# A change to a kernel

A Trainium2 kernel in Tile for eight cores. Each change is traced through the code before it is run; then its result is given, and at the end why.

## The inputs

From the reference program:

~~~python
kernel_name = 'mk_decoder_postln_d1_seqx_r4_2f5556'
~~~

The reference program's inputs, by name, type and shape, before any split over the cores:

~~~text
x: bfloat16 [8, 256, 512]
ctx_1024: bfloat16 [8, 256, 256]
fside_BxSx2_0: bfloat16 [8, 256, 2]
L0_attn_Wq: bfloat16 [2048, 512]
L0_attn_bq: bfloat16 [2048]
L0_attn_Wk: bfloat16 [512, 512]
L0_attn_bk: bfloat16 [512]
L0_attn_Wv: bfloat16 [512, 512]
L0_attn_bv: bfloat16 [512]
L0_attn_Wo: bfloat16 [512, 2048]
L0_xattn_Wq: bfloat16 [512, 512]
L0_xattn_Wkv: bfloat16 [256, 1024]
L0_xattn_Wout: bfloat16 [512, 512]
L0_xattn_bout: bfloat16 [512]
L0_ffn_gate_w: bfloat16 [16, 512]
L0_ffn_expert_bias: bfloat16 [16]
L0_ffn_w_gate: bfloat16 [16, 256, 512]
L0_ffn_w_up: bfloat16 [16, 256, 512]
L0_ffn_w_down: bfloat16 [16, 512, 256]
L0_ffn_sw_gate: bfloat16 [256, 512]
L0_ffn_sw_up: bfloat16 [256, 512]
L0_ffn_sw_down: bfloat16 [512, 256]
~~~

## The kernel

This version passes the check below.

~~~python
import numpy as np
import concourse.bass as bass
from concourse import mybir
from concourse.masks import make_identity
from concourse.replica_groups import get_cc_xor_peer_info
AF = mybir.ActivationFunctionType
ALU = mybir.AluOpType
BF = mybir.dt.bfloat16
F16 = mybir.dt.float16
F32 = mybir.dt.float32
PSUM = bass.MemoryType.PSUM
P = 128
ALL = ("core_a", "core_b", "hbm")
TWO_PI = float(2 * np.pi)
MAGIC = 12582912.0
SAFE = 70.0
def input_shard_spec():
    return {
        "x": (ALL, None, None),
        "ctx_1024": (ALL, None, None),
        "fside_BxSx2_0": (ALL, None, None),
    }
def _consts():
    p = np.arange(P)
    j = p % 16
    t = np.zeros((P, 16), np.float32)
    t[:, 0] = 10000.0 ** (-((j % 8) // 2) / 4.0)
    t[:, 1] = np.where(p % 2 == 0, -1.0, 1.0)
    t[:, 2] = ((p // 16) % 2 == 0).astype(np.float32)
    t[:, 3] = ((p // 16) % 2 == 1).astype(np.float32)
    t[:, 4] = -0.5
    t[p, 8 + p // 16] = 1.0
    return t
def _onehot():
    t = np.zeros((16, 16, P), np.float16)
    for e in range(16):
        t[e, e, :] = 1.0
    return t.reshape(16, 16 * P)
def kernel(tc, ins, outs):
    nc = tc.nc
    te, ve, se, ge, sp = nc.tensor, nc.vector, nc.scalar, nc.gpsimd, nc.sync
    ET = mybir.EngineType
    with (
        tc.tile_pool(name="w", bufs=1) as w,
        tc.tile_pool(name="wk2", bufs=2) as wk2,
        tc.tile_pool(name="wk3", bufs=3) as wk3,
        tc.tile_pool(name="hp", bufs=8) as hp,
        tc.tile_pool(name="hq", bufs=4) as hq,
        tc.tile_pool(name="ew", bufs=11) as ewp,
        tc.tile_pool(name="t2", bufs=11) as t2p,
        tc.tile_pool(name="b8", bufs=3) as b8p,
        tc.tile_pool(name="ps", bufs=2, space=PSUM) as ps,
    ):
        def ew(shape):
            return ewp.tile(shape, BF, name="ew", tag="ew")
        def t2(shape, dt):
            return t2p.tile(shape, dt, name="t2", tag="t2")
        def b8(shape, dt):
            return b8p.tile(shape, dt, name="b8", tag="b8")
        def psA(shape, dt=F32):
            return ps.tile(shape, dt, name="A", tag="A", bufs=2)
        def psB(shape, dt=F32):
            return ps.tile(shape, dt, name="B", tag="B", bufs=4)
        pos = w.tile([P, 2, 2], BF, name="pos")
        se.dma_start(out=pos[:], in_=ins["fside_BxSx2_0"][0].rearrange("(t p) a -> p t a", p=P))
        cst = w.tile([P, 16], F32, name="cst")
        se.dma_start(out=cst[:], in_=nc.inline_tensor(_consts(), name="cst_tab")[:, :])
        xT = t2([P, 4, 256], BF)
        sp.dma_start_transpose(out=xT[:], in_=ins["x"][0])
        brow = w.tile([1, 1536], BF, name="brow")
        se.dma_start(out=brow[:, 0:512], in_=ins["L0_attn_bk"][:].unsqueeze(0))
        se.dma_start(out=brow[:, 512:1024], in_=ins["L0_attn_bv"][:].unsqueeze(0))
        se.dma_start(out=brow[:, 1024:1536], in_=ins["L0_xattn_bout"][:].unsqueeze(0))
        bqn = w.tile([16, 128], BF, name="bqn")
        se.dma_start(out=bqn[:], in_=ins["L0_attn_bq"][:].rearrange("(h d) -> h d", h=16))
        wkvT = ew([P, 2, 4, 512])
        sp.dma_start_transpose(out=wkvT[:, 0], in_=ins["L0_attn_Wk"][:, :])
        sp.dma_start_transpose(out=wkvT[:, 1], in_=ins["L0_attn_Wv"][:, :])
        wqT = [ew([P, 2, 4, 512]) for i in range(2)]
        for i in range(4):
            sp.dma_start_transpose(out=wqT[i // 2][:, i % 2], in_=ins["L0_attn_Wq"][i * 512:(i + 1) * 512, :])
        woT = [ew([P, 8, 512]) for i in range(2)]
        for i in range(4):
            sp.dma_start_transpose(out=woT[i // 2][:, (i % 2) * 4:(i % 2) * 4 + 4, :], in_=ins["L0_attn_Wo"][:, i * 512:(i + 1) * 512])
        ctxT = w.tile([P, 2, 256], BF, name="ctxT")
        sp.dma_start_transpose(out=ctxT[:], in_=ins["ctx_1024"][0])
        wx = ew([P, 4096])
        wkv = wx[:, 0:2048].rearrange("p (a f) -> p a f", a=2)
        sp.dma_start(out=wkv, in_=ins["L0_xattn_Wkv"][:, :].rearrange("(a p) f -> p a f", p=P))
        xwq = wx[:, 2048:4096].rearrange("p (a f) -> p a f", a=4)
        sp.dma_start(out=xwq, in_=ins["L0_xattn_Wq"][:, :].rearrange("(a p) f -> p a f", p=P))
        wy = ew([P, 4096])
        wout = wy[:, 0:2048].rearrange("p (a f) -> p a f", a=4)
        sp.dma_start(out=wout, in_=ins["L0_xattn_Wout"][:, :].rearrange("(a p) f -> p a f", p=P))
        xwS = wy[:, 2048:4096].rearrange("p (a f) -> p a f", a=4)
        gwT = w.tile([P, 4, 16], BF, name="gwT")
        sp.dma_start_transpose(out=gwT[:], in_=ins["L0_ffn_gate_w"][:, :])
        ebias = w.tile([P, 16], BF, name="ebias")
        sp.dma_start(out=ebias[:], in_=ins["L0_ffn_expert_bias"][:].unsqueeze(0).to_broadcast([P, 16]))
        oh = w.tile([16, 16, P], F16, name="oh")
        sp.dma_start(out=oh[:].rearrange("p a b -> p (a b)"), in_=nc.inline_tensor(_onehot(), name="oh_tab")[:, :])
        swg = w.tile([P, 4, 256], BF, name="swg")
        swu = w.tile([P, 4, 256], BF, name="swu")
        swd = w.tile([P, 2, 512], BF, name="swd")
        sp.dma_start_transpose(out=swg[:], in_=ins["L0_ffn_sw_gate"][:, :])
        sp.dma_start_transpose(out=swu[:], in_=ins["L0_ffn_sw_up"][:, :])
        sp.dma_start_transpose(out=swd[:], in_=ins["L0_ffn_sw_down"][:, :])
        wz = w.tile([P, 512], BF, name="wz")
        ve.memset(wz[:], 0.0)
        idb = w.tile([P, P], BF, name="idb")
        make_identity(nc, idb[:])
        idh = w.tile([P, P], F16, name="idh")
        ge.tensor_copy(idh[:], idb[:])
        ones = w.tile([1, 256], BF, name="ones")
        ve.memset(ones[:], 1.0)
        on128 = w.tile([P, P], BF, name="on128")
        ve.memset(on128[:], 1.0)
        va = w.tile([P, 2, 4, 129], F16, name="va")
        ge.memset(va[:, :, :, 128:129], 1.0)
        vx = w.tile([P, 2, 32, 17], F16, name="vx")
        ge.memset(vx[:, :, :, 16:17], 1.0)
        def ln_stats(src):
            st = wk3.tile([P, 6], F32, name="st")
            ve.bn_stats(st[:], src)
            mv = wk3.tile([P, 2], F32, name="mv")
            ve.bn_aggr(mv[:], st[:])
            rs = wk3.tile([P, 1], F32, name="rs")
            ve.tensor_scalar(rs[:], mv[:, 1:2], 1e-5, None, op0=ALU.add)
            ge.tensor_tensor(rs[:], rs[:], cst[:, 4:5], op=ALU.pow)
            return mv, rs
        def ln_hilo(src, hi, lo, act=False):
            mv, rs = ln_stats(src)
            xf = wk2.tile([P, 512], F32, name="xf", tag="xf")
            if act:
                nm = wk3.tile([P, 1], F32, name="nm")
                ve.scalar_tensor_tensor(nm[:], mv[:, 0:1], -1.0, rs[:], op0=ALU.mult, op1=ALU.mult)
                ve.tensor_scalar(hi, src, mv[:, 0:1], rs[:], op0=ALU.subtract, op1=ALU.mult)
                se.activation(xf[:], src, AF.Identity, scale=rs[:], bias=nm[:])
            else:
                ve.tensor_scalar(hi, src, mv[:, 0:1], rs[:], op0=ALU.subtract, op1=ALU.mult)
                ve.tensor_scalar(xf[:], src, mv[:, 0:1], rs[:], op0=ALU.subtract, op1=ALU.mult)
            ge.tensor_tensor(lo, xf[:], hi, op=ALU.subtract)
        def transpose_to(dst, src, t, pool=None):
            tp = (pool or psB)([P, 4, P], F16)
            for k in range(4):
                te.transpose(tp[:, k, :], src[:, t, k * P:(k + 1) * P], idh[:])
            ve.tensor_copy(dst[:, :, t * P:(t + 1) * P], tp[:])
        region = tc.manual_schedule(engines={ET.PE, ET.Activation, ET.DVE, ET.Pool})
        region.__enter__()
        warm = psB([P, 512])
        for i in range(9):
            te.matmul(warm[:], lhsT=wz[:, 0:P], rhs=wz[:], start=True, stop=True)
        prep = w.tile([P, 2, 8, 2, 8], BF, name="prep")
        for t in range(2):
            for a in range(2):
                ge.tensor_copy(prep[:, t, :, a, :], pos[:, t, a:a + 1].unsqueeze(2).to_broadcast([P, 8, 8]))
        pp = psB([P, 2, P], BF)
        for t in range(2):
            te.transpose(pp[:, t, :], prep[:, t].rearrange("p a b c -> p (a b c)"), idb[:])
        ang = t2([P, 2, 256], F32)
        ve.tensor_scalar(ang[:, 0, :], pp[:].rearrange("p a b -> p (a b)"), cst[:, 0:1], float(np.pi / 2), op0=ALU.mult, op1=ALU.add)
        ve.tensor_scalar(ang[:, 1, :], pp[:].rearrange("p a b -> p (a b)"), cst[:, 0:1], None, op0=ALU.mult)
        nrev = t2([P, 2, 256], F32)
        ve.tensor_scalar(nrev[:], ang[:], 1.0 / TWO_PI, MAGIC, op0=ALU.mult, op1=ALU.add)
        ve.tensor_scalar(nrev[:], nrev[:], -MAGIC, None, op0=ALU.add)
        ve.scalar_tensor_tensor(ang[:], nrev[:], -TWO_PI, ang[:], op0=ALU.mult, op1=ALU.add)
        lim = float(np.float32(3.1415925))
        ve.tensor_scalar(ang[:], ang[:], lim, -lim, op0=ALU.min, op1=ALU.max)
        CS = w.tile([P, 2, 256], F32, name="CS")
        se.activation(CS[:], ang[:], AF.Sin)
        ge.tensor_scalar(CS[:, 1, :], CS[:, 1, :], cst[:, 1:2], 0.0, op0=ALU.mult, op1=ALU.add)
        bqp = psB([P, 16], BF)
        te.transpose(bqp[:], bqn[:], idb[0:16, 0:16])
        nbq = w.tile([P, 16], F32, name="nbq")
        bq1 = w.tile([P, 16], F32, name="bq1")
        ve.tensor_scalar(nbq[:], bqp[:], -1.0, None, op0=ALU.mult)
        ve.tensor_scalar(bq1[:], bqp[:], 1.0, None, op0=ALU.add)
        sk = t2([P, 2, 512], BF)
        for t in range(2):
            kp = psB([P, 512])
            te.matmul(kp[:], lhsT=ones[:, 0:128], rhs=brow[:, 0:512], start=True, stop=False)
            for k in range(4):
                te.matmul(kp[:], lhsT=xT[:, k, t * P:(t + 1) * P], rhs=wkvT[:, 0, k, :], start=False, stop=k == 3)
            m_ = hq.tile([P, 512], BF, name="hq", tag="hq")
            se.activation(m_[:], kp[:], AF.Relu, scale=-1.0)
            e_ = hq.tile([P, 512], BF, name="hq", tag="hq")
            se.activation(e_[:], m_[:], AF.Exp, scale=-1.0)
            ve.scalar_tensor_tensor(sk[:, t, :], kp[:], 1.0, e_[:], op0=ALU.add, op1=ALU.max)
        for t in range(2):
            vp = psB([P, 512])
            te.matmul(vp[:], lhsT=ones[:, 0:128], rhs=brow[:, 512:1024], start=True, stop=False)
            for k in range(4):
                te.matmul(vp[:], lhsT=xT[:, k, t * P:(t + 1) * P], rhs=wkvT[:, 1, k, :], start=False, stop=k == 3)
            ve.tensor_copy(va[:, t, :, 0:128], vp[:].rearrange("p (g e) -> p g e", g=4))
        sq = b8([P, 16, 256], BF)
        aT = b8([P, 16, 256], F16)
        kv = w.tile([P, 4, 129], BF, name="kv")
        ats = {}
        qst = {}
        def q_mm(i):
            qp = psA([P, 4, 256])
            e_ = wk2.tile([P, 4, 256], BF, name="qe")
            m_ = wk2.tile([P, 4, 256], BF, name="qm")
            for f in range(4):
                for k in range(4):
                    te.matmul(qp[:, f, :], lhsT=wqT[i // 2][:, i % 2, k, f * P:(f + 1) * P], rhs=xT[:, k, :], start=k == 0, stop=k == 3)
            for f in range(4):
                h = i * 4 + f
                se.activation(m_[:, f, :], qp[:, f, :], AF.Relu, scale=-1.0, bias=nbq[:, h:h + 1])
            for f in (0, 2):
                se.activation(e_[:, f:f + 2, :], m_[:, f:f + 2, :], AF.Exp, scale=-1.0)
            qst[i] = (qp, e_)
        def q_fin(i):
            qp, e_ = qst[i]
            for f in range(4):
                h = i * 4 + f
                ve.scalar_tensor_tensor(sq[:, h, :], qp[:, f, :], bq1[:, h:h + 1], e_[:, f, :], op0=ALU.add, op1=ALU.max)
        def kv_all():
            for g in range(4):
                kvp = psB([P, 129])
                for t in range(2):
                    te.matmul(kvp[:], lhsT=sk[:, t, g * P:(g + 1) * P], rhs=va[:, t, g, :], start=t == 0, stop=t == 1)
                ve.tensor_copy(kv[:, g, :], kvp[:])
        def attn_mm(i):
            np_ = psB([P, 2, 4])
            for t in range(2):
                for j in range(4):
                    te.matmul(np_[:, t, j:j + 1], lhsT=sq[:, 4 * i + j, t * P:(t + 1) * P], rhs=kv[:, i, 128:129], start=True, stop=True)
            rec = wk2.tile([P, 2, 4, 1], F32, name="rec")
            ve.tensor_scalar(rec[:, :, :, 0], np_[:], 1e-6, None, op0=ALU.add)
            ve.reciprocal(rec[:], rec[:])
            for t in range(2):
                ap_ = psB([P, 4, P])
                for j in range(4):
                    te.matmul(ap_[:, j, :], lhsT=sq[:, 4 * i + j, t * P:(t + 1) * P], rhs=kv[:, i, 0:128], start=True, stop=True)
                at = hp.tile([P, 4, P], F16, name="h", tag="h")
                ve.tensor_tensor(at[:], ap_[:], rec[:, t].to_broadcast([P, 4, P]), op=ALU.mult)
                ats[i, t] = at
        def attn_tr(i):
            for t in range(2):
                tp = psB([P, 4, P], F16)
                for j in range(4):
                    te.transpose(tp[:, j, :], ats[i, t][:, j, :], idh[:])
                dst = aT[:, 4 * i:4 * i + 4, t * P:(t + 1) * P]
                if t == 0:
                    ve.tensor_copy(dst, tp[:])
                else:
                    se.copy(dst, tp[:])
        wkS = t2([P, 2, 512], BF)
        def swap(dst, src):
            v0 = src.rearrange("p a (f two) -> p a f two", two=2)
            v1 = dst.rearrange("p a (f two) -> p a f two", two=2)
            ge.tensor_copy(v1[:, :, :, 0], v0[:, :, :, 1])
            ge.tensor_copy(v1[:, :, :, 1], v0[:, :, :, 0])
        kM = [w.tile([P, 4, 256], F16, name=f"kM{o}") for o in range(2)]
        kr = t2([P, 4, 256], F16)
        def ctx_k(c):
            rp = psB([P, 2, 256])
            for s, l_ in enumerate((wkv, wkS)):
                for k in range(2):
                    te.matmul(rp[:, s, :], lhsT=l_[:, k, c * P:(c + 1) * P], rhs=ctxT[:, k, :], start=k == 0, stop=k == 1)
            t12 = wk3.tile([P, 2, 256], F16, name="t12")
            ve.tensor_tensor(t12[:], rp[:], CS[:], op=ALU.mult)
            ve.tensor_tensor(kr[:, c, :], t12[:, 0, :], t12[:, 1, :], op=ALU.add)
        kb = w.tile([P, 4, 8], F16, name="kb")
        def k_mask():
            for o in range(2):
                ve.tensor_scalar(kM[o][:], kr[:], cst[:, 2 + o:3 + o], None, op0=ALU.mult)
        def k_bound():
            kmx = w.tile([P, 4], F32, name="kmx")
            ve.tensor_reduce(kmx[:], kr[:], axis=mybir.AxisListType.X, op=ALU.max, apply_absolute_value=True)
            ve.tensor_tensor(kb[:], cst[:, 8:16].unsqueeze(1).to_broadcast([P, 4, 8]), kmx[:].unsqueeze(2).to_broadcast([P, 4, 8]), op=ALU.mult)
        def ctx_v(t):
            vp = psB([P, 512])
            for k in range(2):
                te.matmul(vp[:], lhsT=ctxT[:, k, t * P:(t + 1) * P], rhs=wkv[:, k, 512:1024], start=k == 0, stop=k == 1)
            se.copy(vx[:, t, :, 0:16], vp[:].rearrange("p (h d) -> p h d", d=16))
        wo_ps = {}
        def wo(t, i):
            if i == 0:
                wo_ps[t] = psB([P, 512])
                for k in range(4):
                    te.matmul(wo_ps[t][:, k * P:(k + 1) * P], lhsT=xT[:, k, t * P:(t + 1) * P], rhs=idb[:], start=k == 0, stop=False)
            for h in range(4 * i, 4 * i + 4):
                te.matmul(wo_ps[t][:], lhsT=aT[:, h, t * P:(t + 1) * P], rhs=woT[h // 8][:, h % 8, :], start=False, stop=h == 15)
        x1h = t2([P, 2, 512], F16)
        x1l = t2([P, 2, 512], F16)
        x1T = t2([P, 4, 256], F16)
        q_mm(0)
        kv_all()
        q_fin(0)
        q_mm(1)
        attn_mm(0)
        q_fin(1)
        q_mm(2)
        attn_tr(0)
        q_mm(3)
        attn_mm(1)
        q_fin(2)
        wo(0, 0)
        attn_tr(1)
        attn_mm(2)
        swap(wkS[:], wkv[:, :, 0:512])
        swap(xwS, xwq)
        q_fin(3)
        wo(0, 1)
        ctx_v(0)
        attn_tr(2)
        ctx_v(1)
        attn_mm(3)
        wo(0, 2)
        ctx_k(0)
        attn_tr(3)
        ctx_k(1)
        ctx_k(2)
        ctx_k(3)
        k_mask()
        k_bound()
        wo(0, 3)
        ln_hilo(wo_ps[0][:], x1h[:, 0, :], x1l[:, 0, :], act=True)
        wo(1, 0)
        wo(1, 1)
        wo(1, 2)
        transpose_to(x1T, x1h, 0, psA)
        eg, eu, ed = {}, {}, {}
        def load_experts(k):
            g_, u_, d_ = ew([P, 4, 1024]), ew([P, 4, 1024]), ew([P, 2, 2048])
            sp.dma_start_transpose(out=g_[:], in_=ins["L0_ffn_w_gate"][4 * k:4 * k + 4].rearrange("e i h -> (e i) h"))
            sp.dma_start_transpose(out=u_[:], in_=ins["L0_ffn_w_up"][4 * k:4 * k + 4].rearrange("e i h -> (e i) h"))
            sp.dma_start_transpose(out=d_[:], in_=ins["L0_ffn_w_down"][4 * k:4 * k + 4].rearrange("e h i -> (e h) i"))
            eg[k], eu[k], ed[k] = g_, u_, d_
        for k in range(4):
            load_experts(k)
        qr = t2([P, 4, 256], F16)
        ob = t2([P, 2, 512], F16)
        oT = t2([P, 4, 256], F16)
        def qproj(t, cc, pool=None):
            ts = slice(t * P, (t + 1) * P)
            rp = (pool or psB)([P, 2, 2, P])
            for c2 in range(2):
                c = cc * 2 + c2
                for s, l_ in enumerate((xwq, xwS)):
                    for k in range(4):
                        te.matmul(rp[:, c2, s, :], lhsT=l_[:, k, c * P:(c + 1) * P], rhs=x1T[:, k, ts], start=k == 0, stop=k == 3)
            t12 = wk3.tile([P, 2, 2, P], F16, name="t12")
            ve.tensor_tensor(t12[:], rp[:], CS[:, :, ts].unsqueeze(1).to_broadcast([P, 2, 2, P]), op=ALU.mult)
            ve.tensor_tensor(qr[:, cc * 2:cc * 2 + 2, ts], t12[:, :, 0, :], t12[:, :, 1, :], op=ALU.add)
        gsc = w.tile([P, 2], F32, name="gsc")
        gfl = w.tile([P, 2], F32, name="gfl")
        gi = w.tile([P, 1], mybir.dt.int32, name="gi")
        gps = {}
        def guard_bound(t):
            ts = slice(t * P, (t + 1) * P)
            aq = wk3.tile([P, 4, P], F16, name="aq", tag="t12")
            if t == 0:
                se.activation(aq[:], qr[:, :, ts], AF.Abs)
            else:
                ve.scalar_tensor_tensor(aq[:], qr[:, :, ts], -1.0, qr[:, :, ts], op0=ALU.mult, op1=ALU.max)
            gp_ = psB([P, 33])
            for c in range(4):
                te.matmul(gp_[:, c * 8:c * 8 + 8], lhsT=aq[:, c, :], rhs=kb[:, c, :], start=True, stop=True)
            bm = wk3.tile([P, 1], F32, name="bm")
            ve.reduce_max(bm[:], gp_[:, 0:32], axis=mybir.AxisListType.X)
            vi = wk3.tile([P, 1], BF, name="vi")
            ve.tensor_scalar(vi[:], bm[:], 4.0 * SAFE, None, op0=ALU.is_gt)
            gps[t] = (gp_, vi)
        def guard_count(t):
            gp_, vi = gps[t]
            te.matmul(gp_[:, 32:33], lhsT=on128[:], rhs=vi[:], start=True, stop=True)
            ve.tensor_scalar(gsc[:, t:t + 1], gp_[:, 32:33], 0.5, 0.25, op0=ALU.is_lt, op1=ALU.mult)
            ve.tensor_scalar(gfl[:, t:t + 1], gp_[:, 32:33], 0.5, None, op0=ALU.is_gt)
            if t == 1:
                ve.tensor_tensor(gi[:], gfl[:, 0:1], gfl[:, 1:2], op=ALU.add)
        O = {}
        PTs = {}
        def logits(t, c, rr, warmers):
            ts = slice(t * P, (t + 1) * P)
            L = psA([P, 2, 2, 2, P])
            for i in range(warmers):
                te.matmul(L[:, 0].rearrange("p a b c -> p (a b c)"), lhsT=wz[:, 0:P], rhs=wz[:], start=True, stop=True)
            for o in range(2):
                for kt in range(2):
                    for r2 in range(2):
                        r = rr * 2 + r2
                        te.matmul(L[:, r2, o, kt, :], lhsT=kM[o][32 * r:32 * r + 32, c, kt * P:(kt + 1) * P],
                                  rhs=qr[32 * r:32 * r + 32, c, ts], start=True, stop=True)
            PT = wk3.tile([P, 2, 2, 2, P], BF, name="PT")
            se.activation(PT[:], L[:], AF.Exp, scale=gsc[:, t:t + 1])
            PTs[t, c, rr] = PT
        def pv(t, c, rr):
            if c % 2 == 0 and rr == 0:
                O[t, c // 2] = psB([P, 16, 17])
            O_, PT = O[t, c // 2], PTs[t, c, rr]
            for r2 in range(2):
                for o in range(2):
                    head = c * 8 + (rr * 2 + r2) * 2 + o
                    for kt in range(2):
                        te.matmul(O_[:, head % 16, :], lhsT=PT[:, r2, o, kt, :], rhs=vx[:, kt, head, :], start=kt == 0, stop=kt == 1)
        def norm_o(t, half):
            O_ = O[t, half]
            rc = wk2.tile([P, 16, 1], F32, name="rc")
            ve.reciprocal(rc[:], O_[:, :, 16:17])
            ve.tensor_tensor(ob[:, t, half * 256:(half + 1) * 256].rearrange("p (h d) -> p h d", d=16), O_[:, :, 0:16],
                             rc[:].to_broadcast([P, 16, 16]), op=ALU.mult)
        def trans_o(t, half):
            tp = psB([P, 2, P], F16)
            for j in range(2):
                te.transpose(tp[:, j, :], ob[:, t, half * 256 + j * P:half * 256 + (j + 1) * P], idh[:])
            ve.tensor_copy(oT[:, half * 2:half * 2 + 2, t * P:(t + 1) * P], tp[:])
        x2h = t2([P, 2, 512], F16)
        x2l = t2([P, 2, 512], F16)
        x2T = t2([P, 4, 256], F16)
        x2lT = t2([P, 4, 256], F16)
        cbT = w.tile([16, 256], F16, name="cbT")
        ebf = w.tile([P, 16], F32, name="ebf")
        ge.tensor_copy(ebf[:], ebias[:])
        def post(t, act=False):
            op_ = psB([P, 512])
            te.matmul(op_[:], lhsT=ones[:, 0:128], rhs=brow[:, 1024:1536], start=True, stop=False)
            te.matmul(op_[:], lhsT=idh[:], rhs=x1h[:, t, :], start=False, stop=False)
            te.matmul(op_[:], lhsT=idh[:], rhs=x1l[:, t, :], start=False, stop=False)
            for k in range(4):
                te.matmul(op_[:], lhsT=oT[:, k, t * P:(t + 1) * P], rhs=wout[:, k, :], start=False, stop=k == 3)
            ln_hilo(op_[:], x2h[:, t, :], x2l[:, t, :], act)
        cbs = {}
        def router(t):
            ts = slice(t * P, (t + 1) * P)
            lg = psB([P, 16])
            for s, src in enumerate((x2T, x2lT)):
                for k in range(4):
                    te.matmul(lg[:], lhsT=src[:, k, ts], rhs=gwT[:, k, :], start=s == 0 and k == 0, stop=s == 1 and k == 3)
            sc = wk2.tile([P, 16], F32, name="sc")
            ve.tensor_scalar(sc[:], lg[:], -87.0, None, op0=ALU.max)
            se.activation(sc[:], sc[:], AF.Exp, scale=-1.0)
            ve.tensor_scalar(sc[:], sc[:], 1.0, None, op0=ALU.add)
            ve.reciprocal(sc[:], sc[:])
            sbb = wk2.tile([P, 16], F32, name="sbb")
            ve.tensor_tensor(sbb[:], sc[:], ebf[:], op=ALU.add)
            mx = wk2.tile([P, 8], F32, name="mx")
            ve.max(mx[:], sbb[:])
            mk = wk2.tile([P, 16], F32, name="mk")
            ve.tensor_scalar(mk[:], sbb[:], mx[:, 3:4], None, op0=ALU.is_ge)
            ve.tensor_tensor(mk[:], mk[:], sc[:], op=ALU.mult)
            sm = wk2.tile([P, 1], F32, name="sm")
            ve.reduce_sum(sm[:], mk[:], axis=mybir.AxisListType.X)
            ve.reciprocal(sm[:], sm[:])
            cb = wk2.tile([P, 16], F16, name="cb")
            ve.tensor_scalar(cb[:], mk[:], sm[:], None, op0=ALU.mult)
            cbs[t] = cb
        def comb_tr(t):
            cp = psB([16, P], F16)
            te.transpose(cp[:], cbs[t][:], idh[:])
            ve.tensor_copy(cbT[:, t * P:(t + 1) * P], cp[:])
        def expert(e):
            if e < 0:
                return swg, swu, swd, 0, 0
            return eg[e // 4], eu[e // 4], ed[e // 4], (e % 4) * 256, (e % 4) * 512
        FILL = tuple(range(-1, 7))
        gub = {}
        def gate_up_t(gu, e, t):
            wg, wu, _, off, _ = expert(e)
            for s, w_ in enumerate((wg, wu)):
                for i in range(2):
                    for k in range(4):
                        te.matmul(gu[:, s, i, :], lhsT=w_[:, k, off + i * P:off + (i + 1) * P], rhs=x2T[:, k, t * P:(t + 1) * P], start=k == 0, stop=k == 3)
        def fill(e, evac, fresh=True):
            gu = psB([P, 2, 2, P])
            gate_up_t(gu, e, 0)
            j = (e + 1) // 2
            if fresh and e % 2 == 1:
                tg = "qe" if j % 2 == 0 else "qm"
                gub[j] = wk2.tile([P, 2, 2, 2, P], F16, name=tg, tag=tg)
            evac(gub[j][:, (e + 1) % 2], gu[:])
        def exact_xattn(t):
            ts = slice(t * P, (t + 1) * P)
            for c in range(4):
                for r in range(4):
                    L = psA([P, 2, 256])
                    for o in range(2):
                        te.matmul(L[:, o, :], lhsT=qr[32 * r:32 * r + 32, c, ts], rhs=kM[o][32 * r:32 * r + 32, c, :], start=True, stop=True)
                    nm = wk3.tile([P, 2], F32, name="emax")
                    ve.reduce_max(nm[:], L[:], axis=mybir.AxisListType.X)
                    ve.tensor_scalar(nm[:], nm[:], -0.25, None, op0=ALU.mult)
                    Pq = wk3.tile([P, 2, 256], BF, name="PT", tag="PT")
                    for o in range(2):
                        se.activation(Pq[:, o, :], L[:, o, :], AF.Exp, scale=0.25, bias=nm[:, o:o + 1])
                    tp = psB([P, 2, 2, P], BF)
                    for o in range(2):
                        for kt in range(2):
                            te.transpose(tp[:, o, kt, :], Pq[:, o, kt * P:(kt + 1) * P], idb[:])
                    PT = wk3.tile([P, 2, 2, P], BF, name="PT", tag="PT")
                    ve.tensor_copy(PT[:], tp[:])
                    head = c * 8 + r * 2
                    O_ = psB([P, 2, 17])
                    for o in range(2):
                        for kt in range(2):
                            te.matmul(O_[:, o, :], lhsT=PT[:, o, kt, :], rhs=vx[:, kt, head + o, :], start=kt == 0, stop=kt == 1)
                    rc = wk2.tile([P, 2, 1], F32, name="rc2")
                    ve.reciprocal(rc[:], O_[:, :, 16:17])
                    ve.tensor_tensor(ob[:, t, head * 16:head * 16 + 32].rearrange("p (h d) -> p h d", d=16), O_[:, :, 0:16],
                                     rc[:].to_broadcast([P, 2, 16]), op=ALU.mult)
        steps = [(t, c, rr) for t in range(2) for c in range(4) for rr in range(2)]
        qproj(0, 0, psA)
        qproj(0, 1, psA)
        wo(1, 3)
        guard_bound(0)
        guard_count(0)
        ln_hilo(wo_ps[1][:], x1h[:, 1, :], x1l[:, 1, :])
        hooks = {
            3: [lambda: transpose_to(x1T, x1h, 1)],
            4: [lambda: qproj(1, 0), lambda: norm_o(0, 0)],
            5: [lambda: qproj(1, 1), lambda: trans_o(0, 0)],
            6: [lambda: guard_bound(1)],
            7: [lambda: guard_count(1)],
            8: [lambda: norm_o(0, 1)],
            9: [lambda: trans_o(0, 1)],
            10: [lambda: post(0)],
            12: [lambda: norm_o(1, 0)],
            14: [lambda: transpose_to(x2T, x2h, 0), lambda: trans_o(1, 0)],
            15: [lambda: fill(-1, ve.tensor_copy)],
        }
        warmers = {2: 1, 3: 1, 6: 1, 7: 1, 8: 1, 9: 1, 11: 1, 12: 1, 13: 1, 14: 1}
        for i, s_ in enumerate(steps):
            logits(*s_, warmers.get(i, 0))
            if i:
                pv(*steps[i - 1])
            for f in hooks.get(i, []):
                f()
        fill(0, ve.tensor_copy)
        pv(*steps[15])
        norm_o(1, 1)
        transpose_to(x2lT, x2l, 0)
        fill(1, se.copy)
        trans_o(1, 1)
        router(0)
        fill(2, se.copy)
        post(1, act=True)
        fill(3, se.copy)
        fill(4, se.copy)
        comb_tr(0)
        fill(5, se.copy)
        fill(6, se.copy)
        transpose_to(x2T, x2h, 1)
        transpose_to(x2lT, x2l, 1)
        unsafe = nc.values_load(gi[0:1, 0:1], min_val=0, max_val=2)
        with tc.If(unsafe > 0):
            for t in range(2):
                exact_xattn(t)
                trans_o(t, 0)
                trans_o(t, 1)
                post(t)
                transpose_to(x2T, x2h, t)
                transpose_to(x2lT, x2l, t)
            router(0)
            comb_tr(0)
            for e in FILL:
                fill(e, ve.tensor_copy, fresh=False)
        cw = b8([P, 16, 256], F16)
        y = [psB([P, 512]) for _ in range(2)]
        for t in range(2):
            te.matmul(y[t][:], lhsT=idh[:], rhs=x2h[:, t, :], start=True, stop=False)
        def pair_mm(j, between=None):
            gu = psA([P, 2, 2, 2, P])
            for d in range(2):
                gate_up_t(gu[:, d], 2 * j - 1 + d, 1)
                if d == 0 and between:
                    between()
            return gu
        def pair_hidden(j, gu):
            h_ = hq.tile([P, 2, 2, 256], BF, name="hq", tag="hq")
            s_ = wk2.tile([P, 2, 2, 256], BF, name="xf", tag="xf")
            for t, src in ((0, gub[j]), (1, gu)):
                ts = slice(t * P, (t + 1) * P)
                se.activation(s_[:, :, :, ts], src[:, :, 0], AF.Silu)
                ve.tensor_tensor(h_[:, :, :, ts], src[:, :, 1], s_[:, :, :, ts], op=ALU.mult)
            return h_
        def pair_scale(j, h_):
            d = 1 if j == 0 else 0
            ve.tensor_tensor(h_[:, d:2], h_[:, d:2], cw[:, 2 * j - 1 + d:2 * j + 1, :].unsqueeze(2).to_broadcast([P, 2 - d, 2, 256]), op=ALU.mult)
        def hidden(e):
            wg, wu, _, off, _ = expert(e)
            h_ = hp.tile([P, 2, 256], BF, name="h", tag="h")
            s_ = wk3.tile([P, 2, 256], BF, name="sil")
            gu = psA([P, 2, 2, 256])
            for s, w_ in enumerate((wg, wu)):
                for i in range(2):
                    for k in range(4):
                        te.matmul(gu[:, s, i, :], lhsT=w_[:, k, off + i * P:off + (i + 1) * P], rhs=x2T[:, k, :], start=k == 0, stop=k == 3)
            se.activation(s_[:], gu[:, 0], AF.Silu)
            ve.tensor_tensor(h_[:], gu[:, 1], s_[:], op=ALU.mult)
            if e >= 0:
                ve.tensor_tensor(h_[:], h_[:], cw[:, e:e + 1, :].to_broadcast([P, 2, 256]), op=ALU.mult)
            return h_
        def down(h_, e, t):
            _, _, wd, _, off = expert(e)
            for i in range(2):
                te.matmul(y[t][:], lhsT=h_[:, i, t * P:(t + 1) * P], rhs=wd[:, i, off:off + 512], start=False, stop=e == 15 and i == 1)
        def cw_pair(e):
            cwp = psB([P, 2, 256])
            for j in range(2):
                te.matmul(cwp[:, j, :], lhsT=oh[:, e + j, :], rhs=cbT[:], start=True, stop=True)
            se.copy(cw[:, e:e + 2, :], cwp[:])
        LATE = 10
        every = [b8([P, 8, 512], BF) for _ in range(2)]
        for t in range(2):
            ge.memset(every[t][:], 0.0)
        gp = pair_mm(0, lambda: router(1))
        gp1 = pair_mm(1)
        hps = {0: pair_hidden(0, gp)}
        comb_tr(1)
        cw_pair(0)
        hps[1] = pair_hidden(1, gp1)
        cw_pair(2)
        pair_scale(0, hps[0])
        gp = pair_mm(2)
        pair_scale(1, hps[1])
        gp1 = pair_mm(3)
        hps[2] = pair_hidden(2, gp)
        cw_pair(4)
        cw_pair(6)
        pend = []
        prev = None
        for e in range(7, 16):
            if e % 2 == 0 and e >= 8:
                cw_pair(e)
            h_ = hidden(e)
            if e == 7:
                pair_scale(2, hps[2])
                hps[3] = pair_hidden(3, gp1)
                pair_scale(3, hps[3])
                for j in range(4):
                    for d in range(2):
                        for t in range(2):
                            down(hps[j][:, d], 2 * j - 1 + d, t)
            if prev is not None:
                down(prev[0], prev[1], 0)
                if prev[1] >= LATE:
                    pend.append(prev)
                else:
                    down(prev[0], prev[1], 1)
            prev = (h_, e)
        down(prev[0], prev[1], 0)
        for a in pend:
            down(a[0], a[1], 1)
        down(prev[0], prev[1], 1)
        def final(t):
            mv, rs = ln_stats(y[t][:])
            yo = w.tile([P, 512], BF, name=f"yo{t}")
            ve.tensor_scalar(yo[:], y[t][:], mv[:, 0:1], rs[:], op0=ALU.subtract, op1=ALU.mult)
            return yo
        with tc.collective(replica_groups=[list(range(8))], shared_outs=[e_[:] for e_ in every], sems=2) as cc:
            for t in range(2):
                yo = final(t)
                recv = cc.sems[t]
                for arm in tc.SwitchCoreId([ET.Pool], n=128):
                    rank = arm.logical % 8
                    if rank == 0:
                        cc.wait_entry_barrier(synchronizes=[every[t][:]])
                        total = sum(bin(get_cc_xor_peer_info(arm.logical + r, r).peer_dma_mask).count("1") for r in range(1, 8))
                        cc.wait_inc(recv, total, acquire=[every[t][:]])
                    else:
                        peer = get_cc_xor_peer_info(arm.logical, rank)
                        cc.remote_dma(every[t][:, rank, :], yo[:], remote_sem=recv, pid=peer.peer_pid,
                                      routing_id=peer.peer_routing_id, dma_engine_mask=peer.peer_dma_mask)
                ts = slice(t * P, (t + 1) * P)
                sp.dma_start(out=outs[0][0, ts, :], in_=yo[:])
                sp.dma_start(out=outs[0][1:8, ts, :].rearrange("r p f -> p r f"), in_=every[t][:, 1:8, :])
        region.__exit__(None, None, None)
~~~

## The check

Each version is built for the chip and then run in the instruction-level simulator with its race detector on. The run must end, and the outputs must be finite and agree with the reference within bounds. A version can fail by a data race, a semaphore race, a deadlock, NaN or inf, wrong values, a read of memory that it has not written, or a refusal by the build. The simulator fills memory that was never written with NaN and refuses most reads of bytes that still belong to an earlier tile. Tile gives a tile its slot at its first write; tiles of one tag take their slots in the order in which the code first writes them, while other ready work may be reordered; a deadlock over slots is found when the kernel is built. The race detector takes semaphore waits and drains, with what follows from them, as order. Queue order serves between TensorE's matmuls and transposes, except in the row-tile case below; on another engine it does not order a compute instruction's write after an earlier compute instruction's read, whatever the distance. It also counts as data races, when nothing orders them, two engines on one PSUM bank and 32-partition quadrant, reads included; two matmuls from different row tiles of one tiling mode into one bank and quadrant; and two Pool instructions in which different Q7 cores both read or both write the same 16 partitions, the cores being counted from each operand's start partition. A wait on an engine's compute instruction covers its earlier compute instructions. Most reads of SBUF or PSUM bytes last written under another tensor's name are refused, padding included.

## Change 1, to the kernel above

~~~diff
--- before.py
+++ after.py
@@ -315,13 +315,14 @@
         ctx_k(2)
         ctx_k(3)
         k_mask()
-        k_bound()
         wo(0, 3)
         ln_hilo(wo_ps[0][:], x1h[:, 0, :], x1l[:, 0, :], act=True)
         wo(1, 0)
         wo(1, 1)
         wo(1, 2)
         transpose_to(x1T, x1h, 0, psA)
+        wo(1, 3)
+        k_bound()
         eg, eu, ed = {}, {}, {}
         def load_experts(k):
             g_, u_, d_ = ew([P, 4, 1024]), ew([P, 4, 1024]), ew([P, 2, 2048])
@@ -376,8 +377,9 @@
         def logits(t, c, rr, warmers):
             ts = slice(t * P, (t + 1) * P)
             L = psA([P, 2, 2, 2, P])
-            for i in range(warmers):
-                te.matmul(L[:, 0].rearrange("p a b c -> p (a b c)"), lhsT=wz[:, 0:P], rhs=wz[:], start=True, stop=True)
+            if warmers:
+                for n in (512, 128):
+                    te.matmul(L[:, 0].rearrange("p a b c -> p (a b c)")[:, 0:n], lhsT=wz[:, 0:P], rhs=wz[:, 0:n], start=True, stop=True)
             for o in range(2):
                 for kt in range(2):
                     for r2 in range(2):
@@ -456,28 +458,35 @@
                 return swg, swu, swd, 0, 0
             return eg[e // 4], eu[e // 4], ed[e // 4], (e % 4) * 256, (e % 4) * 512
         FILL = tuple(range(-1, 7))
-        gub = {}
         def gate_up_t(gu, e, t):
             wg, wu, _, off, _ = expert(e)
             for s, w_ in enumerate((wg, wu)):
                 for i in range(2):
                     for k in range(4):
                         te.matmul(gu[:, s, i, :], lhsT=w_[:, k, off + i * P:off + (i + 1) * P], rhs=x2T[:, k, t * P:(t + 1) * P], start=k == 0, stop=k == 3)
-        def fill(e, evac, fresh=True):
+        def fill(e, evac):
             gu = psB([P, 2, 2, P])
             gate_up_t(gu, e, 0)
-            j = (e + 1) // 2
-            if fresh and e % 2 == 1:
-                tg = "qe" if j % 2 == 0 else "qm"
-                gub[j] = wk2.tile([P, 2, 2, 2, P], F16, name=tg, tag=tg)
-            evac(gub[j][:, (e + 1) % 2], gu[:])
+            evac(gub[:, e + 1], gu[:])
+        def refill(group, first, count):
+            with tc.For_i(0, count) as i:
+                gu = psB([P, 2, 2, P])
+                for s, w_ in enumerate((eg[group], eu[group])):
+                    for h in range(2):
+                        for k in range(4):
+                            te.matmul(gu[:, s, h, :], lhsT=w_[:, k, bass.ds(i * 256 + h * P, P)], rhs=x2T[:, k, 0:P], start=k == 0, stop=k == 3)
+                ve.tensor_copy(gub[:, bass.ds(i + first + 1, 1)].rearrange("p o a b c -> p (o a) b c"), gu[:])
         def exact_xattn(t):
             ts = slice(t * P, (t + 1) * P)
-            for c in range(4):
+            with tc.For_i(0, 4) as c:
+                qm = wk2.tile([P, 8, P], F16, name="qm", tag="qm")
+                ve.tensor_tensor(qm[:], qr[:, bass.ds(c, 1), ts].to_broadcast([P, 8, P]), cst[:, 8:16].unsqueeze(2).to_broadcast([P, 8, P]), op=ALU.mult)
+                kc = wk2.tile([P, 256], F16, name="qe", tag="qe")
+                ve.tensor_tensor(kc[:].unsqueeze(1), kM[0][:, bass.ds(c, 1), :], kM[1][:, bass.ds(c, 1), :], op=ALU.add)
                 for r in range(4):
                     L = psA([P, 2, 256])
                     for o in range(2):
-                        te.matmul(L[:, o, :], lhsT=qr[32 * r:32 * r + 32, c, ts], rhs=kM[o][32 * r:32 * r + 32, c, :], start=True, stop=True)
+                        te.matmul(L[:, o, :], lhsT=qm[:, r * 2 + o, :], rhs=kc[:], start=True, stop=True)
                     nm = wk3.tile([P, 2], F32, name="emax")
                     ve.reduce_max(nm[:], L[:], axis=mybir.AxisListType.X)
                     ve.tensor_scalar(nm[:], nm[:], -0.25, None, op0=ALU.mult)
@@ -490,22 +499,22 @@
                             te.transpose(tp[:, o, kt, :], Pq[:, o, kt * P:(kt + 1) * P], idb[:])
                     PT = wk3.tile([P, 2, 2, P], BF, name="PT", tag="PT")
                     ve.tensor_copy(PT[:], tp[:])
-                    head = c * 8 + r * 2
                     O_ = psB([P, 2, 17])
                     for o in range(2):
                         for kt in range(2):
-                            te.matmul(O_[:, o, :], lhsT=PT[:, o, kt, :], rhs=vx[:, kt, head + o, :], start=kt == 0, stop=kt == 1)
+                            te.matmul(O_[:, o, :], lhsT=PT[:, o, kt, :], rhs=vx[:, kt, bass.ds(c * 8 + (r * 2 + o), 1), :].rearrange("p o d -> p (o d)"),
+                                      start=kt == 0, stop=kt == 1)
                     rc = wk2.tile([P, 2, 1], F32, name="rc2")
                     ve.reciprocal(rc[:], O_[:, :, 16:17])
-                    ve.tensor_tensor(ob[:, t, head * 16:head * 16 + 32].rearrange("p (h d) -> p h d", d=16), O_[:, :, 0:16],
+                    ve.tensor_tensor(ob[:, t, bass.ds(c * 128 + r * 32, 32)].rearrange("p (h d) -> p h d", d=16), O_[:, :, 0:16],
                                      rc[:].to_broadcast([P, 2, 16]), op=ALU.mult)
         steps = [(t, c, rr) for t in range(2) for c in range(4) for rr in range(2)]
         qproj(0, 0, psA)
         qproj(0, 1, psA)
-        wo(1, 3)
         guard_bound(0)
         guard_count(0)
         ln_hilo(wo_ps[1][:], x1h[:, 1, :], x1l[:, 1, :])
+        gub = b8([P, 8, 2, 2, P], F16)
         hooks = {
             3: [lambda: transpose_to(x1T, x1h, 1)],
             4: [lambda: qproj(1, 0), lambda: norm_o(0, 0)],
@@ -526,6 +535,7 @@
                 pv(*steps[i - 1])
             for f in hooks.get(i, []):
                 f()
+        unsafe = nc.values_load(gi[0:1, 0:1], min_val=0, max_val=2)
         fill(0, ve.tensor_copy)
         pv(*steps[15])
         norm_o(1, 1)
@@ -542,7 +552,6 @@
         fill(6, se.copy)
         transpose_to(x2T, x2h, 1)
         transpose_to(x2lT, x2l, 1)
-        unsafe = nc.values_load(gi[0:1, 0:1], min_val=0, max_val=2)
         with tc.If(unsafe > 0):
             for t in range(2):
                 exact_xattn(t)
@@ -553,9 +562,11 @@
                 transpose_to(x2lT, x2l, t)
             router(0)
             comb_tr(0)
-            for e in FILL:
-                fill(e, ve.tensor_copy, fresh=False)
+            fill(-1, ve.tensor_copy)
+            refill(0, 0, 4)
+            refill(1, 4, 3)
         cw = b8([P, 16, 256], F16)
+        ge.memset(cw[:, 0, 0:2], 0.0)
         y = [psB([P, 512]) for _ in range(2)]
         for t in range(2):
             te.matmul(y[t][:], lhsT=idh[:], rhs=x2h[:, t, :], start=True, stop=False)
@@ -569,7 +580,7 @@
         def pair_hidden(j, gu):
             h_ = hq.tile([P, 2, 2, 256], BF, name="hq", tag="hq")
             s_ = wk2.tile([P, 2, 2, 256], BF, name="xf", tag="xf")
-            for t, src in ((0, gub[j]), (1, gu)):
+            for t, src in ((0, gub[:, 2 * j:2 * j + 2]), (1, gu)):
                 ts = slice(t * P, (t + 1) * P)
                 se.activation(s_[:, :, :, ts], src[:, :, 0], AF.Silu)
                 ve.tensor_tensor(h_[:, :, :, ts], src[:, :, 1], s_[:, :, :, ts], op=ALU.mult)
~~~

### Trace

**Step 1. The hunks.**
- `k_bound()` moves behind `transpose_to(x1T, x1h, 0, psA)`, and `wo(1, 3)` moves before the expert loads. This touches `kr`, `kb`, `aT`, `wo_ps[1]`.
- Warmers become two matmuls, 512 and 128 columns, into `L[:, 0]`.
- `gub` becomes one tile, `b8([P, 8, 2, 2, P], F16)`, instead of four under `qe`/`qm`. `fill` loses `fresh`.
- `refill` is a `For_i` that rewrites `gub` in the guarded branch.
- `exact_xattn` becomes a `For_i` over `c`, with `qm` and `kc` under the tags `qm` and `qe`, and full-height matmuls.
- `values_load` moves up, to just after the step loop.
- `ge.memset(cw[:, 0, 0:2], 0.0)` is added, and `pair_hidden` reads `gub[:, 2 * j:2 * j + 2]`.

**Step 2. Moved `wo(1, 3)` and `k_bound`.** `wo(1, 3)` reads `aT` for h = 12..15 with t = 1. Those bytes come from `attn_tr(3)`, traced before `ctx_k(1)`, so they are written. Its accumulation group started in `wo(1, 0)` with k = 0, and `stop=h == 15` still falls last. The psA transpose in between uses another bank. `wo_ps[1]` is still read only by the later `ln_hilo`.

`k_bound` reads `kr` and writes `kb`, whose first reader is `guard_bound(0)`, still later. Does the longer life of `kr` starve tag `t2`? First writes run xT, ang, nrev, sk, wkS, kr, x1h, x1l, x1T, qr, ob: eleven for eleven slots. oT, x2h, x2l, x2T and x2lT need five more; xT, ang, nrev, sk and wkS are dead by then. `kr` is not even needed back.

**Step 3. Warmers.** `L[:, 0]` is 2·2·128 = 512 fp32, one bank. The second matmul writes columns 0..127 of the same bank with the same full-height operand `wz[:, 0:P]`, so both are in one row tile. The real matmuls follow with `start=True, stop=True` over all of `L`. Bank `r2` gets only row tile `rr*2 + r2`, as each `r2` indexes its own 2 KiB. PE order serves against the full-array warmers, which are not a different row tile of that 32-row mode. No stale column reaches Exp.

**Step 4. Sizes and writers of `gub`.** 8·2·2·128·2 bytes = 8192, equal to `sq` (16·256·2) and `every` (8·512·2), so tag `b8` does not grow. `evac(gub[:, e + 1], gu[:])` runs for e = -1 (index 0, hook 15), 0 (1), up to 6 (7). All eight indices are written before `pair_hidden(0)` reads 0:2 and `pair_hidden(3)` reads 6:8. No unwritten read here.

**Step 5. Slots of `b8`: three, now six tiles.** First writes in code order are sq, aT, gub, cw, every[0], every[1]. sq, aT and gub fill three slots. `cw`'s first write is the new Pool memset after the If; sq was last read in `attn_mm(3)`, so its slot can go to `cw`. aT was last read in `wo(1, 3)`, so every[0] can follow. every[1] needs gub's slot, whose last readers are the Silu and the multiply of `pair_hidden(3)`, traced later at e = 7.

Can that close a cycle? Pool stops at `ge.memset(every[1][:], 0.0)`. `pair_hidden(3)` needs `gp1`, gub, an `hq` slot and an `xf` slot. `pair_mm(3)` needs a psA slot freed by `pair_hidden(1)`. `pair_scale` needs `cw`, written by `cw_pair` on ScalarE after the Pool memset of cw, which stands ahead of the blocked one. `router(1)`, `comb_tr(1)` and `hidden(7)` use PE, ScalarE and VectorE only. The next Pool compute instruction is the `pow` in `final`. So nothing that gub's release needs sits behind the blocked memset.

Without the added cw memset, every[0] and every[1] would have taken the two free slots and cw would wait on gub; the memset's place in the text prevents that. One residue: were the manual region ordered globally instead of per engine, the forward wait would be refused. The `engines={...}` argument points to per-engine order, but the printed lines do not prove it.

**Step 6. `cw` and `every` data.** `ge.memset(cw[:, 0, 0:2], 0.0)` and `se.copy(cw[:, 0:2, :], ...)` overlap in bytes across two engines. Both are accesses of one tile that Tile tracks, so ScalarE gets a wait. `cw_pair` covers 0..7 and then 8..15, so every read element is written under `cw`. every[1] is memset whole after gub's release. Remote writes go to tiles named in `shared_outs` of `tc.collective`, which is opened behind that memset.

**Step 7. `exact_xattn`.** Is the head selection the same? `t[p, 8 + p // 16] = 1.0` makes slot 2r+o of `qm` keep partitions 32r+16o..+15. kM[0] + kM[1] restores `kr`, since the masks are complementary. The product over 128 rows equals the old 32-row product with kM[o].

At c = 0, r = 0, o = 0 the head is 0; at c = 2, r = 1, o = 1 it is 19; at c = 3, r = 3, o = 1 it is 31, inside `vx`'s 32. `ob` goes up to 384+96+32 = 512. `qm` is 2048 bytes and `kc` 512, within the 2048 of those tags. Both VectorE inputs start at partition 0. O_'s two columns groups finish one after the other, so a second `start` does not hurt a closed sum.

**Step 8. `refill`.** Group 0: i = 0..3, weight columns up to 768+128+128 = 1024, gub indices 1..4. Group 1: i = 0..2, indices 5..7. With `fill(-1)` all eight are rewritten. `eg[1]` and `eu[1]` were already read by fills 4..6, so they are loaded. Output `p (o a) b c` merges strides 512 and 256, which is legal. Loop control inside the If adds a back-edge barrier; its lowering is unprinted.

**Step 9. `values_load`.** `gi` is written in `guard_count(1)` at hook 7, ahead of the new place. Nothing rewrites `gi`, so the value stays valid until the If. Engines merely meet that wait earlier, and none of `guard_count(1)`'s inputs lies behind it.

**Step 10. Weighing.** No wrong byte, race or cycle was found. The riskiest new access is every[1]'s first write into gub's slot; it is closed by `ge.memset(cw[:, 0, 0:2], 0.0)` standing ahead of it, and by the absence of Pool work in `pair_hidden(3)`'s chain. The remaining doubt is a slot deadlock at build and the loops nested in the If. The forecast is a pass.

Verdict before the run: it passes the check (chance of passing: 73 in 100).

### Result

The version passed the check.

## Why change 1 passed

A near version deadlocked:

~~~text
concourse.bass_interp.DeadlockException: Deadlock detected!
Tile b8_1844 (needed by I-1957, InstTensorCopy from kernel.py::612) is waiting for a slot of tag 'b8' (without tag= or offset=, a tile's tag is its name) of pool 'b8' (bufs=3); all of that tag's slots are held by b8_1849, b8_1850, b8_765.
Tile A_2003 (needed by I-2004, InstMatmult from kernel.py::466) is waiting for a slot of tag 'A' (without tag= or offset=, a tile's tag is its name) of pool 'ps' (bufs=2); all of that tag's slots are held by A_1912, A_1969.
If the tiles on a line above must be live at the same time, raise bufs= for their tag or give some of them another tag.
[cut]
~~~

From that version to this one:

~~~diff
--- before.py
+++ after.py
@@ -567,4 +567,5 @@
             refill(1, 4, 3)
         cw = b8([P, 16, 256], F16)
+        ge.memset(cw[:, 0, 0:2], 0.0)
         y = [psB([P, 512]) for _ in range(2)]
         for t in range(2):
~~~

The easiest place to break was tag `b8`: three slots, six tiles, with `gub` now long-lived. The rule, stated with the check, is that a tile takes its slot at its first write. `sq` and `aT` are dead by the end, so two slots are free while `gub` keeps the third until `pair_hidden(3)`.

`ge.memset(cw[:, 0, 0:2], 0.0)` stands before the two `ge.memset(every[t][:], 0.0)`. `cw` and `every[0]` therefore take the free slots. Only the second `every` tile waits for `gub`, and nothing that releases `gub` sits behind it on Pool.

The near version lacks that line. The first write of `cw` was then the copy in `cw_pair(0)`, traced after both memsets. The message fits: counted from the diffs, line 612 of the near version is `se.copy(cw[:, e:e + 2, :], cwp[:])`, so `b8_1844` is `cw`. It waits while `b8_1849` and `b8_1850`, numbered just after it as the two `every` tiles are created just after `cw`, and `b8_765`, by elimination `gub`, hold all slots. ScalarE stops at that copy, ahead of the Silu of `pair_hidden(1)`. Line 466 is the matmul in `gate_up_t`, and I-1957 is numbered between `A_1912` and `A_1969`, as `cw_pair(0)` stands between `pair_mm(1)` and `pair_mm(2)`. So `A_1912`, the tile of `pair_mm(1)`, is not released, and `A_2003`, that of `pair_mm(3)`, cannot get a slot. `pair_hidden(3)` needs `pair_mm(3)`, so `gub` is never freed. Tile found that cycle at build, so the near version yields no program.

On a chip. No chip run of this version is shown, and a pass in the simulator leaves that open.

The trace in hindsight. Step 5 decided it: it named the added memset and predicted that without it "cw would wait on gub", which the near version's message bears out. The result settles two open doubts: the forward wait of the second `every` tile is accepted in the manual region, and `refill` and the loops in `exact_xattn` build inside the If. Steps 5 and 8 left those two partly on unprinted builder behaviour. Whether the run entered the guarded branch is not printed, so its values stay open.

To carry over. When a long-lived tile joins a tag with few slots, list the first writes in code order and let the one that must wait be a tile whose blocked engine holds nothing the slot's release needs.
